# Ternary-style codebook-quantised LoRA linear residual, then a per-token channel-mixing residual

A Trainium2 kernel in raw Bass, and a series of changes to it. Each change is traced through the code, then its result is given.

The kernel folds both residuals into matrices: `blocks` holds the picked expert plus identity, and `m_hi` plus `m_lo` hold the transposed effective weight plus identity. The vector engine computes scales and thresholds, then the quantised weight in two halves, with the first four jump slots of half 0 summed by GpSimd. The tensor engine makes 16 `z` tiles with `make_z`, turns four weight blocks with `turn`, and runs 32 `product` groups over two output halves. The scalar engine evacuates PSUM with `high_z`, `high_m` and `copy_out`, GpSimd forms `z_lo`, and the sync engine loads and stores. PSUM banks are shared between early `z` tiles, turned blocks and products, and the orders that an engine's own queue does not give are made by counted semaphores such as `z_copied`, `turned`, `delta_ready` and `dve_step`.

## The reference

~~~python
import numpy as np
import jax
import jax.numpy as jnp
def _softmax(x, axis=-1):
    return jax.nn.softmax(x, axis=axis)
def _gelu(x):
    return jax.nn.gelu(x, approximate=True)
def _silu(x):
    return jax.nn.silu(x)
def _sigmoid(x):
    return jax.nn.sigmoid(x)
def _layernorm(x, axis=-1, eps=1e-05):
    m = jnp.mean(x, axis=axis, keepdims=True)
    v = jnp.var(x, axis=axis, keepdims=True)
    return (x - m) / jnp.sqrt(v + eps)
def _scatter_add(tgt, idx, src, axis=0):
    return tgt.at[idx].add(src)
def _segment_sum(src, seg, n):
    return jax.ops.segment_sum(src, seg, n)
kernel_name = 'mk_cond_resid_d2_seqx_r8_1b612b'
def setup_inputs(seed: int=0):
    np.random.seed(seed)
    _w = jnp.asarray
    def _rec_inputs():
        import jax
        import jax.numpy as jnp
        _rk = jax.random.key(seed)
        x = -0.000125 + 0.9999 * jax.random.normal(jax.random.fold_in(_rk, 1), (64, 32, 512), jnp.float32)
        _lenS = 32 - jax.random.randint(jax.random.fold_in(_rk, 7), (64,), 0, max(1, 32 // 4) + 1, jnp.int32)
        _lenS2 = 32 - jax.random.randint(jax.random.fold_in(_rk, 8), (64,), 0, max(1, 32 // 4) + 1, jnp.int32)
        condB_codebook = -0.0625 + 0.715345 * jax.random.normal(jax.random.fold_in(_rk, 11), (64,), jnp.float32)
        itok_B_0_15 = jax.random.randint(jax.random.fold_in(_rk, 12), (64,), 0, 16, jnp.int32)
        return (x, condB_codebook, itok_B_0_15)
    x, condB_codebook, itok_B_0_15 = _rec_inputs()
    def _L0_cond_setup():
        import jax, jax.numpy as jnp
        import numpy as np
        GROUP = 128
        LORA_ALPHA = 32.0
        LORA_RANK = 64
        key = jax.random.key(seed)
        k1, k2, k3, k4 = jax.random.split(key, 4)
        O, I = (512, 512)
        x = jax.random.normal(k1, (4, 256, I), dtype=jnp.float32)
        weight = jax.random.normal(k2, (O, I), dtype=jnp.float32) * 0.02
        wg = weight.reshape(O, I // GROUP, GROUP)
        scale_log = jnp.log(jnp.clip(jnp.max(jnp.abs(wg), axis=2, keepdims=True), 1e-05))
        codebook = jnp.array([-1.0, -0.25, 0.0, 1.0], dtype=jnp.float32)
        lora_A = jax.random.normal(k3, (LORA_RANK, I), dtype=jnp.float32) * 0.02
        lora_B = jax.random.normal(k4, (O, LORA_RANK), dtype=jnp.float32) * 0.02
        return {'x': x, 'weight': weight, 'scale_log': scale_log, 'codebook': codebook, 'lora_A': lora_A, 'lora_B': lora_B}
    _L0_cond_all = _L0_cond_setup()
    _L0_cond_in = {k: v for k, v in _L0_cond_all.items() if k in ('weight', 'scale_log', 'lora_A', 'lora_B')}
    del _L0_cond_all
    def _L1_cond_setup():
        import jax, jax.numpy as jnp
        import numpy as np
        B, C, T = (64, 32, 512)
        S, D = (16, 32)
        key = jax.random.key(seed)
        k1, k2, k3 = jax.random.split(key, 3)
        x = jax.random.normal(k1, (B, C, T), dtype=jnp.float32)
        condition = jax.random.randint(k2, (B,), 0, S, dtype=jnp.int64)
        bound = float(np.sqrt(6.0 / C))
        weights = jax.random.uniform(k3, (S, C, D), dtype=jnp.float32, minval=-bound, maxval=bound)
        return {'x': x, 'condition': condition, 'weights': weights}
    _L1_cond_all = _L1_cond_setup()
    _L1_cond_in = {k: v for k, v in _L1_cond_all.items() if k in ('weights',)}
    del _L1_cond_all
    return {'x': x, 'condB_codebook': condB_codebook, 'itok_B_0_15': itok_B_0_15, 'L0_cond_weight': _L0_cond_in['weight'], 'L0_cond_scale_log': _L0_cond_in['scale_log'], 'L0_cond_lora_A': _L0_cond_in['lora_A'], 'L0_cond_lora_B': _L0_cond_in['lora_B'], 'L1_cond_weights': _L1_cond_in['weights']}
def reference(x, condB_codebook, itok_B_0_15, L0_cond_weight, L0_cond_scale_log, L0_cond_lora_A, L0_cond_lora_B, L1_cond_weights):
    import jax
    import jax.numpy as jnp
    def _L0_cond_ref(x, weight, scale_log, codebook, lora_A, lora_B):
        import jax, jax.numpy as jnp
        import numpy as np
        GROUP = 128
        LORA_ALPHA = 32.0
        LORA_RANK = 64
        O, I = weight.shape
        lora_delta = lora_B @ lora_A * (LORA_ALPHA / LORA_RANK)
        cb = codebook / jnp.clip(jnp.max(jnp.abs(codebook)), 1e-08)
        scale = jnp.exp(scale_log)
        wg = (weight + lora_delta).reshape(O, I // GROUP, GROUP)
        normalized = wg / scale
        thresholds = (cb[:-1] + cb[1:]) * 0.5
        idx = jnp.searchsorted(thresholds, normalized, side='left')
        quantized = cb[idx]
        w = jax.lax.stop_gradient(quantized - normalized) + normalized
        w_q = (w * scale).reshape(O, I)
        w_eff = w_q + lora_delta
        return x @ w_eff.T
    def _L1_cond_ref(x, condition, weights):
        import jax, jax.numpy as jnp
        import numpy as np
        B, C, T = (64, 32, 512)
        S, D = (16, 32)
        W = weights[condition]
        return jnp.einsum('bct,bcd->bdt', x, W)
    x = x + _L0_cond_ref(x, L0_cond_weight, L0_cond_scale_log, condB_codebook, L0_cond_lora_A, L0_cond_lora_B)
    x = x + _L1_cond_ref(x, itok_B_0_15, L1_cond_weights)
    return x
_drawn_inputs = setup_inputs
def setup_inputs(seed=0):
    import zlib
    import numpy as np
    out = dict(_drawn_inputs(seed))
    spreads = {}
    factors = {}
    for name, (base, spread) in spreads.items():
        noise = np.random.default_rng([zlib.crc32(name.encode()), seed]).standard_normal(out[name].shape)
        drawn = base * np.exp(spread * noise) if base else spread * noise
        out[name] = jnp.asarray(drawn.astype(out[name].dtype))
    for name, factor in factors.items():
        out[name] = (out[name] * factor).astype(out[name].dtype)
    return out
~~~

## The kernel

This version passes the check below.

~~~python
from contextlib import ExitStack
import concourse.bass as bass
from concourse import mybir
ALU = mybir.AluOpType
ACT = mybir.ActivationFunctionType
F32 = mybir.dt.float32
F32R = mybir.dt.float32r
I32 = mybir.dt.int32
AX_X = mybir.AxisListType.X
P = 128
BIG = 1.5e38
SLOTS = 8
LORA_SCALE = 32.0 / 64.0
LOG2E = 1.4426950408889634
LN2_HI = 0.693359375
LN2_LO = -2.12194440e-4
ROUND = 1.5 * 2.0 ** 23 + 127.0
EXP_COEFFS = [1 / 5040.0, 1 / 720.0, 1 / 120.0, 1 / 24.0, 1 / 6.0, 0.5, 1.0]
def build(nc, x, codebook, tokens, weight, scale_log, lora_a, lora_b, experts, out):
    B, C, T = x.shape
    O, I = weight.shape
    R = lora_a.shape[0]
    L = codebook.shape[0]
    G = scale_log.shape[1]
    NE = experts.shape[0]
    PB = P // C
    RT = B * C // P
    OC = O // P
    IC = I // P
    HALVES = 2
    HO = O // HALVES
    UH = OC // HALVES
    NB_OUT = 3
    STORES = ((4, 4, 4, 4), (4, 4, 4, 2, 1, 1))
    LT = 2
    POOL_SLOTS = (4, 0)
    KEEP_WARM = (8,8)
    WARM_UP = 10
    Z_FIRST = (12,2,1)
    EARLY = sum(Z_FIRST)
    TURN_AT = (12,14)
    assert G == IC and T == I and L == 64
    x_rows = x.rearrange("b c t -> (b c) t").rearrange("(r p) t -> p r t", p=P)
    out_rows = out.rearrange("b c t -> (b c) t").rearrange("(r p) t -> p r t", p=P)
    picked_dram = nc.dram_tensor("picked_dram", (B, C * C), F32, kind="Internal").ap()
    with ExitStack() as ctx:
        def sb(name, shape, dt=F32):
            return ctx.enter_context(nc.sbuf_tensor(name, shape, dt))
        def bank(name, shape):
            return ctx.enter_context(nc.psum_tensor(name, shape, F32))
        def sem(name):
            return ctx.enter_context(nc.semaphore(name))
        x_sb = sb("x_sb", [P, RT, T])
        w_sb = sb("w_sb", [P, OC, I])
        la_sb = sb("la_sb", [R, I])
        lb_sb = sb("lb_sb", [P, OC, R])
        slog = sb("slog", [P, OC, G])
        cb_raw = sb("cb_raw", [P, L])
        tok_sb = sb("tok_sb", [B, 1], I32)
        picked = sb("picked", [B, C * C])
        blocks = sb("blocks", [P, RT, P])
        ident = sb("ident", [P, P])
        cb = sb("cb", [P, L])
        half_cb = sb("half_cb", [P, L])
        cbmax = sb("cbmax", [P, 2])
        tree = sb("tree", [P, L + 1])
        used = sb("used", [P, L])
        unused = sb("unused", [P, L])
        level = sb("level", [P, L])
        held = sb("held", [P, L + 1])
        step = sb("step", [P, L])
        step_up = sb("step_up", [P, L])
        key = sb("key", [P, L])
        junk = sb("junk", [P, 1 + SLOTS, L])
        top = sb("top", [P, SLOTS])
        top_step = sb("top_step", [P, SLOTS])
        base = sb("base", [P, 1])
        count = sb("count", [P, 1])
        count_i = sb("count_i", [P, 1], I32)
        warm_sb = sb("warm_sb", [P, 1])
        NSC = OC * G
        e_x = sb("e_x", [P, NSC])
        e_t = sb("e_t", [P, NSC])
        e_k = sb("e_k", [P, NSC])
        e_r = sb("e_r", [P, NSC])
        e_2k = sb("e_2k", [P, NSC])
        e_p = sb("e_p", [P, 2, NSC])
        scale = sb("scale", [P, OC, G])
        rscale = sb("rscale", [P, OC, G])
        scale_diag = sb("scale_diag", [P, UH, G, P])
        HI = UH * I
        lbt = sb("lbt", [R, O])
        norm = sb("norm", [P, HI])
        jump = sb("jump", [P, 7, HI])
        acc = sb("acc", [P, HI])
        diff = acc
        quant = w_sb
        m_hi = sb("m_hi", [P, IC, O], F32R)
        m_lo = sb("m_lo", [P, IC, O], F32R)
        z_hi = sb("z_hi", [P, RT, IC, P], F32R)
        z_lo = sb("z_lo", [P, RT, IC, P], F32R)
        z_sb = x_sb
        out_sb = x_sb
        delta_ps = bank("delta_ps", [P, UH, I])
        turn_ps = bank("turn_ps", [P, IC, P])
        z_ps = [bank(f"z_ps{i}", [P, IC, P]) for i in range(2)]
        out_ps = bank("out_ps", [P, NB_OUT, 512])
        turn_bank = [turn_ps[:] if u != 1 else out_ps[:, 2].rearrange("p (i n) -> p i n", i=IC) for u in range(OC)]
        early_z = [z_ps[0][:], z_ps[1][:]] + [out_ps[:, k].rearrange("p (i n) -> p i n", i=IC) for k in range(2)]
        def z_bank_no(r):
            return r % (4 if r < EARLY else 2)
        lora_in = sem("lora_in")
        slog_in = sem("slog_in")
        cb_in = sem("cb_in")
        tok_in = sem("tok_in")
        w_in = [sem(f"w_in{u}") for u in range(OC)]
        XD = RT // LT
        x_in = [sem(f"x_in{i}") for i in range(XD)]
        picked_in = sem("picked_in")
        blocks_clear = sem("blocks_clear")
        picked_ready = sem("picked_ready")
        pool_step = sem("pool_step")
        ident_ready = sem("ident_ready")
        blocks_ready = sem("blocks_ready")
        lbt_turned = sem("lbt_turned")
        lbt_ready = sem("lbt_ready")
        delta_ready = sem("delta_ready")
        delta_used = sem("delta_used")
        picked_out = sem("picked_out")
        scale_ready = sem("scale_ready")
        scale_diag_ready = sem("scale_diag_ready")
        jump_ready = sem("jump_ready")
        pool_sum_ready = sem("pool_sum_ready")
        quant_ready = sem("quant_ready")
        warm = sem("warm")
        z_copied = sem("z_copied")
        turned = sem("turned")
        m_hi_ready = sem("m_hi_ready")
        m_lo_ready = sem("m_lo_ready")
        z_ready = sem("z_ready")
        z_hi_ready = sem("z_hi_ready")
        z_lo_ready = sem("z_lo_ready")
        out_ready = sem("out_ready")
        out_copied = sem("out_copied")
        stored = sem("stored")
        dve_step = sem("dve_step")
        search_step = sem("search_step")
        block = ctx.enter_context(nc.Block())
        @block.sync
        def _(sp):
            sp.dma_start(tok_sb[:], tokens.rearrange("(b o) -> b o", o=1)).then_inc(tok_in, 16)
            sp.dma_start(slog[:], scale_log.rearrange("(u p) g one -> p u (g one)", p=P)).then_inc(slog_in, 16)
            sp.dma_start(lb_sb[:], lora_b.rearrange("(u p) r -> p u r", p=P)).then_inc(lora_in, 16)
            sp.dma_start(la_sb[:], lora_a).then_inc(lora_in, 16)
            def load_w(u):
                sp.dma_start(w_sb[:, u], weight[u * P:(u + 1) * P]).then_inc(w_in[u], 16)
            def load_x(i):
                rows = slice(i * LT, (i + 1) * LT)
                sp.dma_start(x_sb[:, rows], x_rows[:, rows]).then_inc(x_in[i], 16)
            load_w(0)
            load_w(1)
            load_x(0)
            sp.wait_ge(picked_ready, 1)
            sp.dma_start(picked_dram, picked[:]).then_inc(picked_out, 16)
            load_x(1)
            sp.wait_ge(picked_out, 16)
            sp.wait_ge(blocks_clear, 1)
            for q in range(PB):
                sp.dma_start(blocks[q * C:(q + 1) * C, :, q * C:(q + 1) * C],
                             picked_dram.rearrange("(r q) (c d) -> q c r d", q=PB, c=C)[q]
                             ).then_inc(blocks_ready, 16)
            for i in range(2, XD):
                load_x(i)
                if i == XD // 2:
                    load_w(2)
                    load_w(3)
            sent = 0
            for h in range(HALVES):
                r = 0
                for k in STORES[h]:
                    sent += 1
                    sp.wait_ge(out_copied, h * RT + r + k)
                    sp.dma_start(out_rows[:, r:r + k, h * HO:(h + 1) * HO],
                                 out_sb[:, r:r + k, h * HO:(h + 1) * HO]).then_inc(stored, 16)
                    r += k
            sp.wait_ge(stored, 16 * sent)
        @block.gpsimd
        def _(pool):
            nc.gpsimd.memset(ident[:], 0.0).then_inc(pool_step, 1)
            pool.wait_ge(pool_step, 1)
            nc.gpsimd.affine_select(out=ident[:], in_=ident[:], compare_op=ALU.not_equal, fill=1.0, base=0,
                                    pattern=[[-1, P]], channel_multiplier=1).then_inc(ident_ready, 1)
            pool.wait_ge(tok_in, 16)
            nc.gpsimd.indirect_dma_start(picked[:], None, experts.rearrange("e c d -> e (c d)"),
                                         bass.IndirectOffsetOnAxis(ap=tok_sb[:, 0:1], axis=0)).then_inc(picked_in, 16)
            nc.gpsimd.memset(blocks[:], 0.0).then_inc(blocks_clear, 1)
            pool.wait_ge(picked_in, 16)
            diagonal = picked[:, 0:C * C:C + 1]
            nc.gpsimd.tensor_scalar(diagonal, diagonal, 1.0, None, ALU.add).then_inc(picked_ready, 1)
            for s in range(1, POOL_SLOTS[0]):
                pool.wait_ge(jump_ready, s + 1)
                if s > 1:
                    pool.wait_ge(pool_sum_ready, s - 1)
                nc.gpsimd.tensor_tensor(jump[:, 0], jump[:, 0], jump[:, s], ALU.add).then_inc(pool_sum_ready, 1)
            for r in range(RT):
                pool.wait_ge(z_copied, r + 1)
                flat = z_hi[:, r].rearrange("p i n -> p (i n)")
                nc.gpsimd.tensor_tensor(z_lo[:, r].rearrange("p i n -> p (i n)"), z_sb[:, r],
                                        flat.bitcast(F32), ALU.subtract).then_inc(z_lo_ready, 1)
        @block.scalar
        def _(act):
            act.dma_start(cb_raw[:], codebook.rearrange("(o l) -> o l", o=1).broadcast_to([P, L])
                          ).then_inc(cb_in, 16)
            act.wait_ge(ident_ready, 1)
            nc.scalar.activation(warm_sb[:], ident[:, 0:1], ACT.Copy).then_inc(warm, 1)
            act.wait_ge(lbt_turned, 1)
            nc.scalar.activation(lbt[:], turn_ps[0:R].rearrange("p a b -> p (a b)"), ACT.Copy,
                                 scale=LORA_SCALE).then_inc(lbt_ready, 1)
            act.wait_ge(scale_ready, 1)
            for u in range(UH):
                for g in range(G):
                    nc.scalar.activation(scale_diag[:, u, g], ident[:], ACT.Copy,
                                         scale=scale[:, u, g:g + 1]).then_inc(scale_diag_ready, 1)
            def high_z(r):
                act.wait_ge(z_ready, r + 1)
                bank = early_z[z_bank_no(r)]
                nc.scalar.activation(z_hi[:, r], bank, ACT.Copy).then_inc(z_hi_ready, 1)
                nc.scalar.activation(z_sb[:, r], bank.rearrange("p i n -> p (i n)"), ACT.Copy
                                     ).then_inc(z_copied, 1)
            def high_m(u):
                act.wait_ge(turned, u + 1)
                nc.scalar.activation(m_hi[:, :, u * P:(u + 1) * P], turn_bank[u], ACT.Copy).then_inc(m_hi_ready, 1)
            def copy_out(n):
                h, r = n // RT, n % RT
                act.wait_ge(out_ready, n + 1)
                nc.scalar.activation(out_sb[:, r, h * HO:(h + 1) * HO], out_ps[:, n % NB_OUT, 0:HO],
                                     ACT.Copy).then_inc(out_copied, 1)
            for u in range(UH):
                for r in range(sum(Z_FIRST[:u]), sum(Z_FIRST[:u + 1])):
                    high_z(r)
                high_m(u)
            for r in range(sum(Z_FIRST[:UH]), EARLY):
                high_z(r)
            for r in range(RT):
                if r + EARLY < RT:
                    high_z(r + EARLY)
                copy_out(r)
                if r == TURN_AT[0]:
                    high_m(2)
                if r == TURN_AT[1]:
                    high_m(3)
            for n in range(RT, 2 * RT):
                copy_out(n)
        @block.tensor
        def _(pe):
            pe.wait_ge(ident_ready, 1)
            for _ in range(WARM_UP):
                nc.tensor.matmul(delta_ps[:, 0, 0:P], ident[:], ident[:], start=True, stop=True)
            pe.wait_ge(lora_in, 32)
            for u in range(OC):
                last = nc.tensor.transpose(turn_ps[0:R, u, :], lb_sb[:, u, :], ident[:])
            last.then_inc(lbt_turned, 1)
            def delta(u):
                if u == 0:
                    pe.wait_ge(lbt_ready, 1)
                if u == UH:
                    pe.wait_ge(delta_used, 1)
                nc.tensor.matmul(delta_ps[:, u % UH], lbt[:, u * P:(u + 1) * P], la_sb[:], start=True,
                                 stop=True).then_inc(delta_ready, 1)
            def make_z(r):
                pe.wait_ge(x_in[r // (RT // XD)], 16)
                if r == 0:
                    pe.wait_ge(blocks_ready, 16 * PB)
                before = [t for t in range(r) if z_bank_no(t) == z_bank_no(r)]
                if before:
                    pe.wait_ge(z_copied, before[-1] + 1)
                for i in range(IC):
                    last = nc.tensor.matmul(early_z[z_bank_no(r)][:, i, :], x_sb[:, r, i * P:(i + 1) * P], blocks[:, r, :],
                                            start=True, stop=True)
                last.then_inc(z_ready, 1)
            def turn(u):
                pe.wait_ge(quant_ready, u + 1)
                if u == 0:
                    pe.wait_ge(scale_diag_ready, UH * G)
                if u >= UH:
                    pe.wait_ge(m_lo_ready, u if u > UH else 1)
                own = slice(u * P, (u + 1) * P)
                for i in range(IC):
                    chunk = slice(i * P, (i + 1) * P)
                    if u >= UH:
                        last = nc.tensor.transpose(turn_bank[u][:, i, :], quant[:, u, chunk], ident[:])
                        continue
                    nc.tensor.matmul(turn_bank[u][:, i, :], quant[:, u, chunk], scale_diag[:, u, i], start=True, stop=False)
                    if i == u:
                        nc.tensor.matmul(turn_bank[u][:, i, :], ident[:], ident[:], start=False, stop=False)
                    last = nc.tensor.matmul(turn_bank[u][:, i, :], la_sb[:, chunk], lbt[:, own], start=False, stop=True)
                last.then_inc(turned, 1)
            def product(n):
                h, r = n // RT, n % RT
                if r == 0:
                    pe.wait_ge(m_hi_ready, (h + 1) * UH)
                    pe.wait_ge(m_lo_ready, (h + 1) * UH)
                if h == 0:
                    pe.wait_ge(z_hi_ready, r + 1)
                    pe.wait_ge(z_lo_ready, r + 1)
                    before = [t for t in range(EARLY) if z_bank_no(t) == 2 + n]
                    if before:
                        pe.wait_ge(z_copied, before[-1] + 1)
                if n >= NB_OUT:
                    pe.wait_ge(out_copied, n - NB_OUT + 1)
                dst = out_ps[:, n % NB_OUT, 0:HO]
                cols = slice(h * HO, (h + 1) * HO)
                k = 0
                for i in range(IC):
                    for zz, mm in ((z_lo, m_hi), (z_hi, m_lo), (z_hi, m_hi)):
                        last = nc.tensor.matmul(dst, zz[:, r, i, :], mm[:, i, cols], start=(k == 0),
                                                stop=(k == 3 * IC - 1))
                        k += 1
                last.then_inc(out_ready, 1)
            delta(0)
            delta(1)
            for _ in range(KEEP_WARM[0]):
                nc.tensor.matmul(out_ps[:, 2, 0:P], ident[:], ident[:], start=True, stop=True)
            delta(2)
            delta(3)
            for _ in range(KEEP_WARM[1]):
                nc.tensor.matmul(out_ps[:, 2, 0:P], ident[:], ident[:], start=True, stop=True)
            make_z(0)
            for r in range(1, Z_FIRST[0]):
                make_z(r)
            turn(0)
            for r in range(Z_FIRST[0], sum(Z_FIRST[:2])):
                make_z(r)
            turn(1)
            for r in range(sum(Z_FIRST[:UH]), EARLY):
                make_z(r)
            for r in range(RT):
                if r + EARLY < RT:
                    make_z(r + EARLY)
                product(r)
                if r == TURN_AT[0]:
                    turn(2)
                if r == TURN_AT[1]:
                    turn(3)
            for n in range(RT, 2 * RT):
                product(n)
        @block.vector
        def _(dve):
            done = [0]
            def run(ins):
                done[0] += 1
                ins.then_inc(dve_step, 1)
                return done[0]
            def need(n):
                dve.wait_ge(dve_step, n)
            V = nc.vector
            dve.wait_ge(slog_in, 16)
            s_in = slog[:].rearrange("p u g -> p (u g)")
            a = run(V.tensor_scalar(e_x[:], s_in, -87.0, 88.0, ALU.max, ALU.min))
            dve.wait_ge(cb_in, 16)
            b = run(V.tensor_reduce(cbmax[:, 0:1], cb_raw[:], AX_X, ALU.max, apply_absolute_value=True))
            need(a)
            a = run(V.tensor_scalar(e_t[:], e_x[:], LOG2E, ROUND, ALU.mult, ALU.add))
            need(b)
            b = run(V.tensor_scalar(cbmax[:, 1:2], cbmax[:, 0:1], 1e-8, None, ALU.max))
            need(a)
            a = run(V.tensor_scalar(e_k[:], e_t[:], ROUND, None, ALU.subtract))
            need(b)
            b = run(V.reciprocal(cbmax[:, 0:1], cbmax[:, 1:2]))
            need(a)
            a = run(V.scalar_tensor_tensor(e_r[:], e_k[:], -LN2_HI, e_x[:], ALU.mult, ALU.add))
            need(b)
            b = run(V.tensor_scalar(cb[:], cb_raw[:], cbmax[:, 0:1], None, ALU.mult))
            need(a)
            a = run(V.scalar_tensor_tensor(e_r[:], e_k[:], -LN2_LO, e_r[:], ALU.mult, ALU.add))
            need(b)
            b = run(V.tensor_scalar(half_cb[:], cb[:], 0.5, None, ALU.mult))
            run(V.tensor_scalar(e_2k[:].bitcast(I32), e_t[:].bitcast(I32), 23, None, ALU.logical_shift_left))
            run(V.memset(tree[:, 0:1], -BIG))
            run(V.memset(tree[:, L:L + 1], BIG))
            run(V.memset(held[:, 0:1], 0.0))
            need(b)
            b = run(V.tensor_tensor(tree[:, 1:L], half_cb[:, 0:L - 1], half_cb[:, 1:L], ALU.add))
            need(a)
            a = run(V.tensor_scalar(e_p[:, 0], e_r[:], EXP_COEFFS[0], None, ALU.mult))
            n_exp = 1
            s = L // 4
            while s >= 1:
                nodes, low, high = tree[:, s:L:2 * s], tree[:, 0:L:2 * s], tree[:, 2 * s:L + 1:2 * s]
                need(b)
                b = run(V.tensor_tensor(nodes, nodes, low, ALU.max))
                need(a)
                a = run(V.scalar_tensor_tensor(e_p[:, n_exp % 2], e_p[:, (n_exp - 1) % 2], EXP_COEFFS[n_exp],
                                               e_r[:], ALU.add, ALU.mult))
                n_exp += 1
                need(b)
                b = run(V.tensor_tensor(nodes, nodes, high, ALU.min))
                s //= 2
            while n_exp < len(EXP_COEFFS):
                need(a)
                a = run(V.scalar_tensor_tensor(e_p[:, n_exp % 2], e_p[:, (n_exp - 1) % 2], EXP_COEFFS[n_exp],
                                               e_r[:], ALU.add, ALU.mult))
                n_exp += 1
            need(b)
            b = run(V.tensor_tensor(used[:], tree[:, 0:L], tree[:, 1:L + 1], ALU.is_lt))
            need(a)
            scale_flat = scale[:].rearrange("p u g -> p (u g)")
            a = run(V.scalar_tensor_tensor(scale_flat, e_p[:, (n_exp - 1) % 2], 1.0, e_2k[:], ALU.add, ALU.mult))
            need(b)
            b = run(V.tensor_scalar(unused[:], used[:], -1.0, 1.0, ALU.mult, ALU.add))
            b2 = run(V.tensor_tensor(level[:], used[:], cb[:], ALU.mult))
            k1 = run(V.tensor_scalar(key[:], used[:], 2 * BIG, -BIG, ALU.mult, ALU.add))
            need(a)
            a = run(V.reciprocal(rscale[:].rearrange("p u g -> p (u g)"), scale_flat))
            dve.sem_inc(scale_ready, 1)
            need(b2)
            b = run(V.tensor_tensor_scan(held[:, 1:L + 1], unused[:], level[:], 0.0, ALU.mult, ALU.add))
            need(k1)
            k1 = run(V.tensor_tensor(key[:], key[:], tree[:, 0:L], ALU.min))
            need(b)
            b = run(V.tensor_tensor(step[:], held[:, 1:L + 1], held[:, 0:L], ALU.subtract))
            need(k1)
            k1 = run(V.max(top[:], key[:]))
            need(b)
            b = run(V.scalar_tensor_tensor(step_up[:], tree[:, 0:L], -BIG, step[:], ALU.is_gt, ALU.mult))
            run(V.scalar_tensor_tensor(junk[:, 0], tree[:, 0:L], -BIG, step[:], ALU.is_equal, ALU.mult,
                                       accum_out=base[:]))
            c = run(V.tensor_reduce(count[:], used[:], AX_X, ALU.add))
            delta_flat = delta_ps[:].rearrange("p u i -> p (u i)")
            used_levels = []
            def half_of_w(h):
                return w_sb[:, h * UH:(h + 1) * UH].rearrange("p u i -> p (u i)")
            def by_scale(flat):
                return flat.rearrange("p (k i) -> p k i", i=I // G)
            def of_groups(scales, h):
                one = scales[:, h * UH:(h + 1) * UH].rearrange("p u (g o) -> p (u g) o", o=1)
                return one.broadcast_to([P, UH * G, I // G])
            def add_lora(h):
                for u in range(h * UH, (h + 1) * UH):
                    dve.wait_ge(w_in[u], 16)
                dve.wait_ge(delta_ready, (h + 1) * UH)
                return run(V.tensor_tensor(half_of_w(h), half_of_w(h), delta_flat, ALU.add))
            def normalize(h, lora_added):
                need(lora_added)
                return run(V.tensor_tensor(by_scale(norm[:]), by_scale(half_of_w(h)), of_groups(rscale, h),
                                           ALU.mult))
            def quantize(h, normalized):
                need(normalized)
                added = {}
                def place(s):
                    return s if s < 4 else 4 + (s - 4) % 3
                def step_over(s):
                    if s - 3 in added and s >= 7:
                        need(added[s - 3])
                    return V.tensor_scalar(jump[:, place(s)], norm[:], top[:, s:s + 1], top_step[:, s:s + 1],
                                           ALU.is_gt, ALU.mult)
                for s in range(POOL_SLOTS[h]):
                    step_over(s).then_inc(jump_ready, 1)
                mine = range(POOL_SLOTS[h], SLOTS)
                j = {s: run(step_over(s)) for s in mine[0:3]}
                need(j[mine[1]])
                a = run(V.scalar_tensor_tensor(acc[:], jump[:, place(mine[0])], base[:, 0:1],
                                               jump[:, place(mine[1])], ALU.add, ALU.add))
                added[mine[0]] = added[mine[1]] = a
                for s in mine[2:]:
                    if s + 1 in mine:
                        j[s + 1] = run(step_over(s + 1))
                    need(max(j[s], a))
                    a = added[s] = run(V.tensor_tensor(acc[:], acc[:], jump[:, place(s)], ALU.add))
                if h == 0:
                    need(levels_counted)
                    used_levels.append(dve.value_load(count_i[0:1, 0:1], min_val=1, max_val=L))
                if POOL_SLOTS[h]:
                    need(a)
                    dve.wait_ge(pool_sum_ready, POOL_SLOTS[h] - 1)
                    a = run(V.tensor_tensor(acc[:], acc[:], jump[:, 0], ALU.add))
                need(a)
                with dve.If(used_levels[0] > SLOTS + 1):
                    first = h * (2 * L + 1)
                    V.memset(acc[:], 0.0).then_inc(search_step, 1)
                    with dve.Fori(0, L) as k:
                        V.tensor_scalar(jump[:, 0], norm[:], tree[:, bass.ds(k, 1)], step[:, bass.ds(k, 1)],
                                        ALU.is_gt, ALU.mult).then_inc(search_step, 1)
                        dve.wait_ge(search_step, k * 2 + (first + 2))
                        V.tensor_tensor(acc[:], acc[:], jump[:, 0], ALU.add).then_inc(search_step, 1)
                        dve.wait_ge(search_step, k * 2 + (first + 3))
                if h == 0:
                    for u in range(UH):
                        cols = slice(u * I, (u + 1) * I)
                        n = run(V.tensor_tensor(diff[:, cols], acc[:, cols], norm[:, cols], ALU.subtract))
                        need(n)
                        V.tensor_tensor(quant[:, u], diff[:, cols], norm[:, cols], ALU.add).then_inc(quant_ready, 1)
                    return
                n = run(V.tensor_tensor(diff[:], acc[:], norm[:], ALU.subtract))
                need(n)
                n = run(V.tensor_tensor(acc[:], diff[:], norm[:], ALU.add))
                need(n)
                n = run(V.tensor_tensor(by_scale(norm[:]), by_scale(acc[:]), of_groups(scale, h), ALU.mult))
                need(n)
                for v in range(UH):
                    u = h * UH + v
                    n = run(V.tensor_tensor(quant[:, u], norm[:, v * I:(v + 1) * I], delta_ps[:, v], ALU.add))
                    need(n)
                    own = quant[:, u, u * P:(u + 1) * P]
                    V.tensor_tensor(own, own, ident[:], ALU.add).then_inc(quant_ready, 1)
            def low_m(u):
                dve.wait_ge(m_hi_ready, u + 1)
                cols = slice(u * P, (u + 1) * P)
                V.tensor_tensor(m_lo[:, :, cols], turn_bank[u], m_hi[:, :, cols].bitcast(F32),
                                ALU.subtract).then_inc(m_lo_ready, 1)
            lora_added = add_lora(0)
            need(max(k1, b))
            for s in range(SLOTS):
                slots_known = run(V.scalar_tensor_tensor(junk[:, 1 + s], key[:], top[:, s:s + 1], step_up[:],
                                                         ALU.is_equal, ALU.mult, accum_out=top_step[:, s:s + 1]))
                if s == 0:
                    need(lora_added)
                    dve.sem_inc(delta_used, 1)
            normalized = normalize(0, lora_added)
            need(c)
            levels_counted = run(V.tensor_copy(count_i[:], count[:]))
            quantize(0, normalized)
            lora_added = add_lora(1)
            low_m(0)
            normalized = normalize(1, lora_added)
            low_m(1)
            quantize(1, normalized)
            low_m(2)
            low_m(3)
INPUTS = ["x", "condB_codebook", "itok_B_0_15", "L0_cond_weight", "L0_cond_scale_log", "L0_cond_lora_A",
          "L0_cond_lora_B", "L1_cond_weights"]
def kernel(**inputs):
    import numpy as np
    import concourse.bacc as bacc
    from concourse.bass_utils import run_bass_kernel_spmd
    nc = bacc.Bacc("TRN2", target_bir_lowering=False, num_devices=1)
    arrays, args = {}, []
    for name in INPUTS:
        a = np.ascontiguousarray(inputs[name])
        arrays[f"in_{name}"] = a
        args.append(nc.dram_tensor(f"in_{name}", a.shape, mybir.dt.from_np(a.dtype), kind="ExternalInput").ap())
    shape = inputs["x"].shape
    args.append(nc.dram_tensor("out_0", shape, F32, kind="ExternalOutput").ap())
    build(nc, *args)
    r = run_bass_kernel_spmd(nc, [arrays], core_ids=[0])
    return r.results[0]["out_0"]
~~~

## The check

Each version is built for the chip and then run in the instruction-level simulator with its race detector on. The run must end, and the outputs must be finite and agree with the reference within bounds. A version can fail by a data race (a PSUM bank conflict among them), a semaphore race, a deadlock, NaN or inf, wrong values, a read of memory that it has not written, or a refusal by the build. The simulator fills memory that was never written with NaN and refuses most reads of bytes that still belong to an earlier tile.

## Change 1, to the kernel above

~~~diff
--- before.py
+++ after.py
@@ -36,7 +36,7 @@
     POOL_SLOTS = (4, 0)
     KEEP_WARM = (8,8)
     WARM_UP = 10
-    Z_FIRST = (12,2,1)
+    Z_FIRST = (11,1,1)
     EARLY = sum(Z_FIRST)
     TURN_AT = (12,14)
     assert G == IC and T == I and L == 64
~~~

The change sets `Z_FIRST` to `(11,1,1)`, so that `EARLY` falls to 13 and fewer `z` tiles are made around `turn(0)` and `turn(1)`. Two things are to be checked: whether every `make_z` and early `product` waits on `z_copied` for the last tile that held its PSUM bank, and whether `high_z` and `high_m` follow the order in which the tensor engine issues `make_z` and `turn`.

With `EARLY` at 13, tile `r` uses bank `r % 4` up to tile 12 and `r % 2` from tile 13; banks 2 and 3 are `out_ps` 0 and 1. `make_z(12)` follows tile 8 in bank 0 and waits for `z_copied` 9. `make_z(13)` follows tile 9 in bank 1 and waits for 10, `make_z(14)` follows tile 12 and waits for 13, `make_z(15)` follows tile 13 and waits for 14. `product(0)` waits for 11 after tile 10, `product(1)` for 12 after tile 11. The second of the two scalar copies from a bank increments `z_copied`, and the Trainium skill ("PSUM — Partial Sum Buffer") calls that queue strict FIFO, so both reads are over.

The tensor engine issues tiles 0 to 10, `turn(0)`, tile 11, `turn(1)`, tile 12, then `make_z(r + EARLY)` before `product(r)`. The scalar engine's ranges are 0 to 10, `high_m(0)`, 11, `high_m(1)`, 12, then `high_z(r + EARLY)` before `copy_out(r)`. Both lists agree, so no scalar wait blocks a copy that the tensor engine needs earlier.

Verdict: it passes the check.

Result: the version passed the check.

## Change 2, to the kernel above

~~~diff
--- before.py
+++ after.py
@@ -36,9 +36,9 @@
     POOL_SLOTS = (4, 0)
     KEEP_WARM = (8,8)
     WARM_UP = 10
-    Z_FIRST = (12,2,1)
+    Z_FIRST = (14,1,1)
     EARLY = sum(Z_FIRST)
-    TURN_AT = (12,14)
+    TURN_AT = (13,15)
     assert G == IC and T == I and L == 64
     x_rows = x.rearrange("b c t -> (b c) t").rearrange("(r p) t -> p r t", p=P)
     out_rows = out.rearrange("b c t -> (b c) t").rearrange("(r p) t -> p r t", p=P)
~~~

The change sets `Z_FIRST` to `(14,1,1)`, which makes `EARLY` equal to `RT`, and moves `TURN_AT` to `(13,15)`. Two things are to be checked: whether `product(0)` and `product(1)` wait until the last early tiles in `out_ps` banks 0 and 1 are copied, and whether `turn(3)` and `high_m(3)` can complete before `product(RT)` waits for `m_hi_ready` and `m_lo_ready`.

With `EARLY` at 16, every tile uses bank `r % 4`, and `r + EARLY < RT` is never true. Tiles 2, 6, 10 and 14 use `out_ps` 0, so `product(0)` waits for `z_copied` 15. Tiles 3, 7, 11 and 15 use `out_ps` 1, so `product(1)` waits for 16. The scalar engine issues `high_z(14)`, `high_m(1)` and `high_z(15)` before `copy_out(0)`, and the tensor engine issues `make_z(14)`, `turn(1)` and `make_z(15)` before `product(0)`. Both counts arrive without any product.

The tensor engine then issues `product(13)`, `turn(2)`, `product(14)`, `product(15)`, `turn(3)`, `product(16)`. Products 14 and 15 wait for `out_copied` 12 and 13, given by copies that stand before `high_m(2)`. `turn(3)` waits for `quant_ready` 4 and `m_lo_ready` 3; the latter comes from `low_m(2)`, which needs `high_m(2)`, placed after `copy_out(13)`. `high_m(3)` stands after `copy_out(15)` and before `copy_out(16)`, and `low_m(3)` waits for `m_hi_ready` 4. None of these waits on `product(16)`, so both its counts reach 4.

Verdict: it passes the check.

Result: the version passed the check.

## Change 3, on top of change 1

~~~diff
--- before.py
+++ after.py
@@ -468,7 +468,7 @@
                     need(max(j[s], a))
                     a = added[s] = run(V.tensor_tensor(acc[:], acc[:], jump[:, place(s)], ALU.add))
                 if h == 0:
-                    need(levels_counted)
+                    need(slots_known + 1)
                     used_levels.append(dve.value_load(count_i[0:1, 0:1], min_val=1, max_val=L))
                 if POOL_SLOTS[h]:
                     need(a)
~~~

The change replaces the wait `need(levels_counted)` before `value_load` with `need(slots_known + 1)`. Two things are to be checked: whether the waits issued before `value_load` reads `count_i` cover the `tensor_copy` that writes it, and whether `slots_known` is bound, when `quantize(0, normalized)` runs, to a `dve_step` count that the engine reaches without that wait blocking.

`count_i` is written by `levels_counted = run(V.tensor_copy(count_i[:], count[:]))`. Let N be the `dve_step` count of the last `top_step` pass, which is `slots_known`. `normalize(0, lora_added)` takes N+1 and the copy takes N+2, so the new wait alone stops one short of the copy. Inside `quantize(0, normalized)` slots 0 to 3 go through `jump_ready`, and slots 4, 5 and 6 take N+3 to N+5. `need(j[mine[1]])` waits for N+4. The first `acc` takes N+6, slot 7 takes N+7, the add of slot 6 takes N+8, and the add of slot 7 is preceded by a wait for N+8. The vector queue is strict FIFO, so N+4 already includes the copy, and these waits stand before `value_load` in the same program.

`slots_known` is assigned in the vector block's own function, and the nested `quantize` reads it from there. The call comes after the eight passes, so the name is bound. N+1 is the value of `normalized`, and `need(normalized)` at the top of `quantize` has already waited for it, so the new wait is met when it is reached.

Verdict: it passes the check.

Result: the version passed the check.

## Change 4, on top of change 1

~~~diff
--- before.py
+++ after.py
@@ -34,7 +34,7 @@
     STORES = ((4, 4, 4, 4), (4, 4, 4, 2, 1, 1))
     LT = 2
     POOL_SLOTS = (4, 0)
-    KEEP_WARM = (8,8)
+    KEEP_WARM = (4, 6)
     WARM_UP = 10
     Z_FIRST = (11,1,1)
     EARLY = sum(Z_FIRST)
@@ -319,6 +319,8 @@
                 last.then_inc(out_ready, 1)
             delta(0)
             delta(1)
+            delta(2)
+            delta(3)
             for _ in range(KEEP_WARM[0]):
                 nc.tensor.matmul(out_ps[:, 2, 0:P], ident[:], ident[:], start=True, stop=True)
             delta(2)
~~~

The change adds a call of `delta(2)` and `delta(3)` before the first warm loop, keeps the later pair, and shortens `KEEP_WARM` to `(4, 6)`. Two things are to be checked: whether each `delta_ready` count that `add_lora` waits for means that no write of `delta_ps` is still to come, and whether every repeated write of `delta_ps` is ordered against the vector engine's reads in `add_lora(1)` and `quantize`.

Each call of `delta` writes `delta_ps[:, u % UH]` and increments `delta_ready` once. The tensor engine now issues `delta(0)` to `delta(3)`, four warm matmuls, then `delta(2)` and `delta(3)` again: six increments. `add_lora(h)` waits for `(h + 1) * UH`, that is 2 and then 4. At count 2 the next write is held by `pe.wait_ge(delta_used, 1)`. At count 4 two more writes, one to each bank of `delta_ps`, are still to come.

The second `delta(2)` waits for `delta_used` 1, which the increment after `add_lora(0)` has already met. So it is not held until `add_lora(1)` has read `delta_flat`, and `add_lora(1)` waits for no count above 4. The read and this write of bank 0 have no order. The values would be equal, but the Trainium skill ("PSUM — Partial Sum Buffer") makes a TensorE write beside a VectorE read of one bank and quadrant a collision that can corrupt the read.

The `delta_ps` reads in `quantize(1, normalized)` come after `low_m(0)`, whose `m_hi_ready` depends on `turn(0)`, issued behind the second pair; the break is in `add_lora(1)`.

Verdict: it fails with a data race.

Result: the version failed with a data race.

~~~text
PsumBankConflict: PSUM bank conflict (core 0): DVE READ(delta_ps) and the earlier PE WRITE(delta_ps) both use PSUM bank 0, partitions 0-31, and nothing orders them: the earlier instruction is PE instruction #23 and engine DVE is only synchronized with PE instructions through #18. Two engines may not access one 2048-byte PSUM bank within the same 32-partition quadrant at the same time, reads included and whether or not their bytes overlap (here partitions 0-127 on PE and 0-127 on DVE): the bank is one single-ported RAM per partition and the hardware does not arbitrate. On trn2 the NEFF runs to completion and NRT reports TRAINIUM_NC_ERROR_TYPE_PSUM_COLLISION (NRT_EXEC_COMPLETED_WITH_ERR, code 1004), a colliding read can return corrupted data and a colliding Activation or DVE write is mostly dropped; measured for every pairing of a PE write, an Activation read or write and a DVE read or write in one block, clean across quadrants and across banks. Order the two with a semaphore wait, or put them on different banks. (neuron-cc's scheduler fences such pairs, in a pass concourse does not run; Tile serializes the accesses to each PSUM bank.)
[cut]
~~~

## Change 5, to the kernel above

~~~diff
--- before.py
+++ after.py
@@ -36,7 +36,7 @@
     POOL_SLOTS = (4, 0)
     KEEP_WARM = (8,8)
     WARM_UP = 10
-    Z_FIRST = (12,2,1)
+    Z_FIRST = (13,1,1)
     EARLY = sum(Z_FIRST)
     TURN_AT = (12,14)
     assert G == IC and T == I and L == 64
@@ -442,6 +442,8 @@
                 return run(V.tensor_tensor(half_of_w(h), half_of_w(h), delta_flat, ALU.add))
             def normalize(h, lora_added):
                 need(lora_added)
+                if h == 0:
+                    dve.sem_inc(delta_used, 1)
                 return run(V.tensor_tensor(by_scale(norm[:]), by_scale(half_of_w(h)), of_groups(rscale, h),
                                            ALU.mult))
             def quantize(h, normalized):
~~~

The change sets `Z_FIRST` to `(13,1,1)`, keeping `EARLY` at 15, and adds a second increment of `delta_used` in `normalize` for the first half. Two things are to be checked: whether every increment of `delta_used` follows the read of `delta_ps` by `add_lora(0)` and suits the wait in `delta(2)`, and whether `high_z` and `high_m` keep the order of `make_z` and `turn`.

`delta_used` has two increments now. One is in the first pass of the `top_step` loop, directly after `need(lora_added)`; the other is in `normalize`, under `if h == 0:`, also after `need(lora_added)`. In both cases `lora_added` is the `dve_step` count of `add_lora(0)`, whose `tensor_tensor` is the read of `delta_flat`. The wait is for that instruction's completion, so neither increment precedes the end of the read. The only wait on the semaphore is `pe.wait_ge(delta_used, 1)` in `delta(2)`. The first increment meets it, and a final count of 2 still satisfies "at least 1".

With `(13,1,1)` the tensor engine issues tiles 0 to 12, `turn(0)`, tile 13, `turn(1)`, tile 14, and tile 15 before `product(0)`. The scalar engine's ranges give `high_z` 0 to 12, `high_m(0)`, 13, `high_m(1)`, 14, and 15 before `copy_out(0)`. The order agrees. The banks follow too: `make_z(14)` follows tile 10 and waits for `z_copied` 11, `make_z(15)` follows tile 13 and waits for 14, and `product(0)` waits for 15 because tile 14 lies in `out_ps` 0.

Verdict: it passes the check.

Result: the version passed the check.

## Change 6, on top of change 1

~~~diff
--- before.py
+++ after.py
@@ -34,11 +34,11 @@
     STORES = ((4, 4, 4, 4), (4, 4, 4, 2, 1, 1))
     LT = 2
     POOL_SLOTS = (4, 0)
-    KEEP_WARM = (8,8)
+    KEEP_WARM = (6,8)
     WARM_UP = 10
     Z_FIRST = (11,1,1)
     EARLY = sum(Z_FIRST)
-    TURN_AT = (12,14)
+    TURN_AT = (13,15)
     assert G == IC and T == I and L == 64
     x_rows = x.rearrange("b c t -> (b c) t").rearrange("(r p) t -> p r t", p=P)
     out_rows = out.rearrange("b c t -> (b c) t").rearrange("(r p) t -> p r t", p=P)
@@ -442,6 +442,8 @@
                 return run(V.tensor_tensor(half_of_w(h), half_of_w(h), delta_flat, ALU.add))
             def normalize(h, lora_added):
                 need(lora_added)
+                if h == 0:
+                    dve.sem_inc(delta_used, 1)
                 return run(V.tensor_tensor(by_scale(norm[:]), by_scale(half_of_w(h)), of_groups(rscale, h),
                                            ALU.mult))
             def quantize(h, normalized):
~~~

The change shortens the first warm loop, moves `TURN_AT` to `(13,15)`, and adds an increment of `delta_used` in `normalize` for the first half. Two things are to be checked: whether `turn(3)`, `high_m(3)` and `low_m(3)` can all finish before `product(RT)` needs their results, and whether both increments of `delta_used` come after `add_lora(0)` has finished reading `delta_ps`.

The tensor engine now issues `product(13)`, `turn(2)`, `product(14)`, `product(15)`, `turn(3)`, `product(16)`. `turn(2)` needs `quant_ready` 3 and `m_lo_ready` 1. Products 14 and 15 need `out_copied` 12 and 13, from `copy_out(11)` and `copy_out(12)`, which stand before `high_m(2)` on the scalar engine. `turn(3)` needs `quant_ready` 4 and `m_lo_ready` 3. `low_m(2)` gives the third count once `m_hi_ready` is 3, and `high_m(2)` gives that after `copy_out(13)`. `high_m(3)` stands between `copy_out(15)` and `copy_out(16)`, and `low_m(3)` waits for `m_hi_ready` 4. Nothing in this chain waits on `product(16)`, so its two waits for 4 are met.

The read of `delta_ps` in `add_lora(0)` has the `dve_step` count `lora_added`. The increment in the `top_step` loop stands after `need(lora_added)`, and the new one in `normalize` stands after another `need(lora_added)`. Both follow the completed read. `delta(2)` asks for `delta_used` 1, so a count of 2 changes nothing. The shorter warm loop only drops two matmuls into `out_ps` 2, whose result no engine reads.

Verdict: it passes the check.

Result: the version passed the check.

## Change 7, on top of change 5

~~~diff
--- before.py
+++ after.py
@@ -36,7 +36,7 @@
     POOL_SLOTS = (4, 0)
     KEEP_WARM = (8,8)
     WARM_UP = 10
-    Z_FIRST = (13,1,1)
+    Z_FIRST = (11,1,1)
     EARLY = sum(Z_FIRST)
     TURN_AT = (12,14)
     assert G == IC and T == I and L == 64
~~~

The change sets `Z_FIRST` to `(11,1,1)`, lowering `EARLY` to 13 while `delta_used` is still incremented twice. Two things are to be checked: whether `make_z(13)` to `make_z(15)` wait on `z_copied` for the last earlier tile in their `z_ps` bank, and whether `product(0)` and `product(1)` wait until the early tiles in `out_ps` are copied.

With `EARLY` at 13, tiles 13, 14 and 15 take banks 1, 0 and 1 by `r % 2`. The last earlier tile in bank 1 before tile 13 is 9, so `make_z(13)` waits for `z_copied` 10. Bank 0 held tiles 0, 4, 8 and 12, so `make_z(14)` waits for 13. Bank 1 held 13 before tile 15, so `make_z(15)` waits for 14. On the scalar engine `high_z(12)` stands before the main loop and `high_z(13)` before `copy_out(0)`, while the tensor engine issues `make_z(14)` only after `product(0)`. So each count has its producer ahead of it.

`out_ps` 0 held tiles 2, 6 and 10, and `product(0)` waits for `z_copied` 11. `out_ps` 1 held 3, 7 and 11, and `product(1)` waits for 12. The increment comes from the second scalar copy out of the bank, behind the first on a strict FIFO queue, so both reads have finished. `product(2)` takes `out_ps` 2, last filled by `turn(1)`; `product(0)` has already waited for `m_lo_ready` 2. The two `delta_used` increments both follow `need(lora_added)`, and `delta(2)` asks for 1.

Verdict: it passes the check.

Result: the version passed the check.
